# A change to a kernel

A Trainium2 kernel in raw Bass. Each change is traced through the code before it is run; then its result is given, and at the end why.

## The inputs

From the reference program:

~~~python
kernel_name = 'mk_adj_resnorm_d4_adj_r2_82d9f9'
~~~

The reference program's inputs, by name, type and shape:

~~~text
x: float32 [4096, 64]
adj: float32 [4096, 4096]
L0_gnn_weight: float32 [64, 64]
L0_gnn_bias: float32 [64]
L1_gnn_W1: float32 [64, 64]
L1_gnn_wih1: float32 [192, 64]
L1_gnn_whh1: float32 [192, 64]
L1_gnn_bih1: float32 [192]
L1_gnn_bhh1: float32 [192]
L1_gnn_W2: float32 [64, 64]
L1_gnn_wih2: float32 [192, 64]
L1_gnn_whh2: float32 [192, 64]
L1_gnn_bih2: float32 [192]
L1_gnn_bhh2: float32 [192]
L2_gnn_W: float32 [64, 64]
L3_gnn_W: float32 [64, 128]
~~~

## The kernel

This version passes the check below. Parts that the changes do not touch are left out, as marked.

~~~python
from contextlib import ExitStack
import concourse.bass as bass
from concourse import mybir
N, D = 4096, 64
P = 128
JB = N // P
GC = 512
G = N // GC
B = GC // P
Q = G // 2
JP = JB // 2
NLOAD = 16
MAX_NEIGH = 100
STEP = 128
KEEP = 127 * STEP
CUT = KEEP - MAX_NEIGH * STEP
SCALE = 256.0
GATE = 4096.0
EPS = 1e-5
ONE = 0x38
SUM_GAIN = 8
QUAD_TOTAL = SUM_GAIN * STEP * P
LAYERS = 5
EARLY = JB - 2 * B
MASKED = (6, 4, 2)
SPREAD = (3, 2, 1)
STEPS = []
for quad in range(G - 1, -1, -1):
    if quad in MASKED:
# ... lines 30 to 32 left out
NS = len(STEPS)
NM = len(MASKED)
ALU = mybir.AluOpType
ACT = mybir.ActivationFunctionType
AX = mybir.AxisListType.X
F32, F16, BF16 = mybir.dt.float32, mybir.dt.float16, mybir.dt.bfloat16
FP8, I16, U16 = mybir.dt.float8e4, mybir.dt.int16, mybir.dt.uint16
def build(nc, a):
    with ExitStack() as ctx:
        def sb(name, shape, dt=F32):
            return ctx.enter_context(nc.sbuf_tensor(name, shape, dt))
        def ps(name, shape):
            return ctx.enter_context(nc.psum_tensor(name, shape, F32))
        def sem(name):
            return ctx.enter_context(nc.semaphore(name))
        adjT = sb("adjT", [P, Q, JB, 2 * GC], FP8)
        x16 = sb("x16", [P, N], F16)
        work = sb("work", [P, 8 * GC])
        m = work[:, 0:2 * GC].rearrange("p (i c) -> p i c", i=2)
        m16 = work[:, 2 * GC:3 * GC].bitcast(F16).rearrange("p (i c) -> p i c", i=2)
        small = [work[:, 3 * GC + i * B * D:3 * GC + (i + 1) * B * D].rearrange("p (b d) -> p b d", b=B) for i in range(7)]
        wq = work[:, 0:4 * GC].bitcast(I16).rearrange("p (k c) -> p k c", k=B)
        seen = [work[:, (4 + i) * GC:(5 + i) * GC].bitcast(I16) for i in range(2)]
        seen2 = work[:, 6 * GC:7 * GC].bitcast(I16)
        dsum = [work[:, 14 * GC // 2 + i * GC // 2:14 * GC // 2 + (i + 1) * GC // 2].bitcast(U16) for i in range(2)]
        xrow = sb("xrow", [P, JB, D])
        hrow = sb("hrow", [P, JB, D])
        S = [sb(f"S{i}", [P, JB, 2 * D], F16) for i in range(2)]
        wgt = sb("wgt", [P, 2, 2, GC], I16)
        yT = sb("yT", [P, 2, GC])
        rz0 = sb("rz", [P, B, 2 * D])
        rz = [rz0[:, :, :], wgt[:, 0, :, :].rearrange("p t c -> p (t c)").bitcast(F32).rearrange("p (b d) -> p b d", b=B)]
        nn, t1, t2, ts, z, zc, sq = small
        stat = sb("stat", [P, 3, 2 * B])
        rstd = sb("rstd", [P, 2 * B])
        mhalf = sb("mhalf", [P, JB])
        ones = sb("ones", [P, GC], BF16)
        cutw = sb("cutw", [P, P], BF16)
        degsum = sb("degsum", [P, JB])
        deg1 = sb("deg1", [P, JB])
        rdeg = sb("rdeg", [P, JB])
        scaleb = sb("scaleb", [P, B])
        dinv = sb("dinv", [P, JB])
        dinvS = sb("dinvS", [P, JB])
        consts = sb("consts", [P, 3 * P + 2 * NM])
        tri = sb("tri", [P, P], BF16)
        fix = sb("fix", [P, P], BF16)
        dtmp = sb("dtmp", [P, GC], U16)
        tri_sum = sb("tri_sum", [P, P], BF16)
        fix_sum = sb("fix_sum", [P, P], BF16)
        eye8 = sb("eye8", [P, P], FP8)
        w_y = sb("w_y", [P, 4 * D])
        gate_pack = x16[:, N // 2:N].bitcast(F32)
        w_h, w_i = [gate_pack[:, 6 * D * i:6 * D * (i + 1)].rearrange("p (l c) -> p l c", l=2) for i in range(2)]
# ... lines 87 to 90 left out
        bias0 = biases[:, 0:D]
        gbias = biases[:, D:9 * D].rearrange("p (l c) -> p l c", l=2)
        brz = biases[:, 9 * D:13 * D].rearrange("p (l c) -> p l c", l=2)
        w_a16 = sb("w_a16", [P, 2, D], F16)
        w_o16 = sb("w_o16", [P, 2, 2, D], F16)
        identity = consts[:, 2 * P:3 * P]
        quad_bias = [consts[:, 3 * P + i:3 * P + i + 1] for i in range(NM)]
        tile_bias = [None] + [consts[:, 3 * P + NM + i:3 * P + NM + i + 1] for i in range(NM)]
        Y = [ps(f"Y{c}", [P, GC]) for c in range(4)]
        both = ps("both", [P, 2, B, 4 * D])
        gates = [both[:, c, :, :] for c in range(2)]
        V = [both[:, 1, 2 * c:2 * c + 2, :].rearrange("p b d -> p (b d)") for c in range(2)]
        def rowsum(odd, half):
            return gates[odd][:, 2 * half, :].rearrange("p (b d) -> p b d", d=D)
        wide = [hrow[:, 2 * B * i:2 * B * (i + 1), :] for i in range(3)]
        picked = [rz0[:, :, :], hrow[:, 6 * B:8 * B, :].rearrange("p b d -> p (b d)").rearrange("p (b c) -> p b c", c=P)]
        load = [sem(f"load{i}") for i in range(NLOAD)]
        first_tile = sem("first_tile")
        w_y_in = sem("w_y_in")
        bias0_in = sem("bias0_in")
        biases_in = sem("biases_in")
        gate_in = sem("gate_in")
        gate_prod = sem("gate_prod")
# ... lines 114 to 117 left out
        const_ready = sem("const_ready")
        bias_added = sem("bias_added")
        v_done = [sem(f"v_done{c}") for c in range(2)]
        w_ready = [sem(f"w_ready{c}") for c in range(2)]
        v_total = [sem(f"v_total{c}") for c in range(2)]
        dsum_ready = sem("dsum_ready")
        dsum_used = sem("dsum_used")
        dsum_step = sem("dsum_step")
        masked_ready = sem("masked_ready")
        masked_used = sem("masked_used")
        seen_step = sem("seen_step")
        spread_ready = sem("spread_ready")
        sum_consts = sem("sum_consts")
        deg_picked = [sem(f"deg_picked{c}") for c in range(2)]
        deg_in = sem("deg_in")
        deg_step = sem("deg_step")
        dinv_pow = sem("dinv_pow")
        dinv_ready = sem("dinv_ready")
        y_done = sem("y_done")
        y_half = sem("y_half")
        m_hi = sem("m_hi")
        m_ready = sem("m_ready")
# ... lines 140 to 149 left out
        chain = sem("chain")
        var_ready = sem("var_ready")
        rstd_ready = sem("rstd_ready")
        rows0_ready = sem("rows0_ready")
# ... lines 154 to 157 left out
        s_ready = sem("s_ready")
        stored = sem("stored")
        UNITS = [[(g * B, B) for g in range(G)] for _ in range(LAYERS)]
        UNITS[-1][-1:] = [(JB - B, B // 2), (JB - B // 2, B // 2)]
        ORDER = [
# ... lines 163 to 166 left out
        ]
        def landing(q, pair):
            return q * JP + ORDER[q].index(pair)
        def in_halves(layer, g):
            return layer in (1, 2, 3) or layer == 4 and g < G - 2
        def adj_tile(q, jb, c):
            return adjT[:, q, jb, c * GC:(c + 1) * GC]
        def bank(layer, g):
            return Y[(layer * G + g + 2) % 4] if layer else Y[g % 2]
        TURNS = {1: 16, 2: 32, 4: 48}
        CONSTS = 10
        X_PARTS = [(G - 1, G), (G - 3, G - 1), (0, G - 3)]
        X_PART = {g: i for i, (lo, hi) in enumerate(X_PARTS) for g in range(lo, hi)}
        block = ctx.enter_context(nc.Block())
        @block.sync
        def _(sp):
            for i, (lo, hi) in enumerate(X_PARTS):
                if i == 2:
                    sp.wait_ge(load[4], 16)
                sp.dma_start(xrow[:, lo * B:hi * B, :], a["xrow"][:, lo * B:hi * B, :]).then_inc(x_in[i], 16)
            sp.dma_start(bias0, a["biases"][:, 0:D].to_broadcast([P, D])).then_inc(bias0_in, 16)
            sp.wait_ge(load[3], 16)
            sp.dma_start(w_y[:, :], a["w_y"]).then_inc(w_y_in, 16)
            sp.wait_ge(load[14], 64)
            sp.dma_start(biases[:, D:13 * D], a["biases"][:, D:13 * D].to_broadcast([P, 12 * D])).then_inc(biases_in, 16)
            sp.dma_start(gate_pack, a["w_gates"]).then_inc(gate_in, 16)
            for layer in TURNS:
                for g in range(G):
                    sp.wait_ge(s_ready, layer * G + g + 1)
                    if layer == 1 and g == G // 2:
                        sp.wait_ge(gate_const, 4)
                    if layer > 1:
                        sp.wait_ge(combined, min(layer, 3) * G - G + g + 1)
                    sp.dma_start_transpose(x16[:, g * GC:(g + 1) * GC].rearrange("p (b r) -> p b r", b=B),
                                           S[layer % 2][:, g * B:(g + 1) * B, :].rearrange("p b d -> p (b d)"))\
                        .then_inc(xT_in[g], 16)
            for u, (b0, nb) in enumerate(UNITS[-1]):
                sp.wait_ge(rows_ready, 3 * G + u + 1)
                sp.dma_start(a["out"][:, b0:b0 + nb, :], xrow[:, b0:b0 + nb, :]).then_inc(stored, 16)
            sp.wait_ge(stored, 16 * len(UNITS[-1]))
        @block.gpsimd
        def _(pool):
            def root(n, blocks):
                pool.wait_ge(var_ready, n + 1)
                nc.gpsimd.tensor_tensor(rstd[:, 0:blocks], stat[:, 2, 0:blocks], mhalf[:, 0:blocks], ALU.pow)\
                    .then_inc(rstd_ready, 1)
            def split_rows(layer, g):
                blk = slice(g * B, (g + 1) * B)
                pool.wait_ge(rows_ready, (layer - 1) * G + g + 1)
                scale = dinvS[:, blk] if layer == 2 else scaleb[:, 0:B]
                pool.wait_ge(s_ready, (layer + 1) * G + g)
                rows = hrow if layer == 1 else xrow
                nc.gpsimd.tensor_tensor(ts[:, :, :], rows[:, blk, :], scale[:, :, None].to_broadcast([P, B, D]), ALU.mult)\
                    .then_inc(t_ready, 1)
                pool.wait_ge(t_ready, (layer - 1) * G + g + 1)
                pool.wait_ge(hi_ready, (layer - 1) * G + g + 1)
                s = S[(layer + 1) % 2][:, blk, :]
                nc.gpsimd.tensor_tensor(s[:, :, D:2 * D], ts[:, :, :], s[:, :, 0:D], ALU.subtract).then_inc(s_ready, 1)
            for q in range(Q):
                for n in range(JP):
                    i = q * JP + n
                    if i >= NLOAD:
                        pool.wait_ge(load[i % NLOAD], 16 * (i // NLOAD))
                    jp = ORDER[q][n]
                    if i == 0:
# ... lines 232 to 256 left out
        def _(act):
            act.dma_start(consts[:, 0:P], a["consts"][:, 0:P]).then_inc(tri_in, 16)
            act.dma_start(consts[:, P:3 * P + 2 * NM], a["consts"][:, P:3 * P + 2 * NM]).then_inc(consts_in, 16)
            def take_y(layer, g):
                e = layer * G + g
                act.wait_ge(y_done, e + 1)
                if layer == 0:
                    if g >= 2:
                        act.wait_ge(combined, g - 1)
                    nc.scalar.activation(yT[:, 0, :], Y[0][:, :], ACT.Copy).then_inc(y0_out[0], 1)
                    return
                nb = UNITS[layer][g][1]
                if in_halves(layer, g):
                    if e < G + 2:
                        act.wait_ge(combined, e - 1)
                    else:
                        act.wait_ge(y_out, e - G - 1)
                    nc.scalar.activation(yT[D:P, e % 2, :], bank(layer, g)[0:D, :], ACT.Copy, scale=1.0 / SCALE).then_inc(y_half, 1)
                else:
                    act.wait_ge(combined, e - 1)
                    nc.scalar.activation(yT[:, e % 2, 0:nb * P], bank(layer, g)[:, 0:nb * P], ACT.Copy).then_inc(y_out, 1)
            def hi_of_m(layer, g):
                e = layer * G + g
                act.wait_ge(y_out, e - G + 1)
                if e >= G + 2:
                    act.wait_ge(combined, e - 1)
                nc.scalar.activation(m16[D:P, e % 2, :], m[D:P, e % 2, :], ACT.Copy).then_inc(m_hi, 1)
            def hi_of_rows(layer, g):
                blk = slice(g * B, (g + 1) * B)
                hi = S[(layer + 1) % 2][:, blk, 0:D]
                if layer == 2:
                    act.wait_ge(t_ready, G + g + 1)
                    nc.scalar.activation(hi, ts[:, :, :], ACT.Copy).then_inc(hi_ready, 1)
                else:
                    act.wait_ge(rows_ready, (layer - 1) * G + g + 1)
                    rows = hrow if layer == 1 else xrow
                    nc.scalar.activation(hi, rows[:, blk, :], ACT.Copy, scale=SCALE).then_inc(hi_ready, 1)
            for q in range(Q):
                tiles = 0
                for s, (kind, at) in enumerate(STEPS):
                    sums = sum(step[0] == "quad" for step in STEPS[:s])
                    for c in range(2):
                        act.wait_ge(v_done[c], q * NS + s + 1)
                        if q == 0 and s == STEPS.index(("quad", MASKED[0])) and c == 0:
                            act.wait_ge(consts_in, 16)
                        if kind == "quad":
                            e = q * NM + MASKED.index(at)
                            if e >= 2:
                                act.wait_ge(masked_ready, B * (e - 1))
                            nc.scalar.activation(seen[e % 2][:, c * GC:(c + 1) * GC], V[c][:, :], ACT.Relu, bias=quad_bias[sums])\
                                .then_inc(w_ready[c], 1)
                        else:
                            nc.scalar.activation(wgt[:, c, tiles % 2, :], V[c][:, :], ACT.Relu,
                                                 **({"bias": tile_bias[sums]} if sums else {})).then_inc(w_ready[c], 1)
                    tiles += kind == "tile"
                take_y(0, 2 * q)
            def seed(layer, g):
                e = (layer - 1) * G + g
                if layer == 1 and g < 2:
                    act.wait_ge(opened, g + 1)
                    act.wait_ge(gate_const, 4)
                else:
                    act.wait_ge(n_in, e - 1)
                nc.scalar.activation(gates[g % 2][:, :, :], gbias[:, layer - 1, None, :].to_broadcast([P, B, 4 * D]), ACT.Copy)\
                    .then_inc(seeded, 1)
            def gate(layer, g):
                e = layer * G + g
                act.wait_ge(combined, e + 1)
                if e > G + 1:
                    act.wait_ge(rows_ready, e - G - 1)
                nc.scalar.activation(rz[g % 2], gates[g % 2][:, :, D:3 * D], ACT.Sigmoid, scale=1.0 / GATE)\
                    .then_inc(rz_ready, 1)
            def new(layer, g):
                act.wait_ge(n_in, (layer - 1) * G + g + 1)
                nc.scalar.activation(nn[:, :, :], t2[:, :, :], ACT.Tanh).then_inc(n_ready, 1)
            for layer in range(1, LAYERS):
# ... lines 333 to 366 left out
        def _(dve):
            steps, last = [0], [0, 0]
            def did(ins):
                steps[0] += 1
                ins.then_inc(chain, 1)
            def after():
                dve.wait_ge(chain, steps[0])
            def both_halves(step, signal=None):
                for h in range(2):
                    if last[h] > 0:
                        dve.wait_ge(chain, last[h])
                    ins = step(h)
                    if h == 1 and signal is not None:
                        ins.then_inc(signal, 1)
                    else:
                        did(ins)
                        last[h] = steps[0]
            def halves(blocks):
                return [slice(h * blocks // 2, (h + 1) * blocks // 2) for h in range(2)]
            def norm(n, z, zc, sq, dst, ready, meanwhile=None):
                H = halves(z.shape[1])
# ... lines 388 to 402 left out
                nc.vector.tensor_tensor(dst, zc, rstd[:, 0:blocks, None].to_broadcast([P, blocks, D]), ALU.mult)\
                    .then_inc(ready, 1)
            def take_y(layer, g):
                e = layer * G + g
                if layer == 0:
                    dve.wait_ge(y_done, e + 1)
                    if g >= 2:
                        dve.wait_ge(combined, g - 1)
                    nc.vector.tensor_copy(yT[:, 1, :], Y[1][:, :]).then_inc(y0_out[1], 1)
                else:
                    dve.wait_ge(y_half, e - G + 1)
                    nc.vector.scalar_tensor_tensor(out=m[D:P, e % 2, :], in0=bank(layer, g)[D:P, :], scalar=1.0 / SCALE,
                                                   in1=yT[D:P, e % 2, :], op0=ALU.mult, op1=ALU.add).then_inc(y_out, 1)
            def m_lo(e):
                dve.wait_ge(m_hi, e - G + 1)
                nc.vector.tensor_tensor(m16[0:D, e % 2, :], m[D:P, e % 2, :], m16[D:P, e % 2, :], ALU.subtract)\
                    .then_inc(m_ready, 1)
            def rows0_out(q):
                dve.wait_ge(rstd_ready, q + 1)
                nc.vector.tensor_tensor(xrow[:, 2 * q * B:(2 * q + 2) * B, :], wide[1],
                                        rstd[:, :, None].to_broadcast([P, 2 * B, D]), ALU.mult).then_inc(rows0_ready, 1)
            def rows0(q, out=True):
                pair = xrow[:, 2 * q * B:(2 * q + 2) * B, :]
                if q == 0:
                    dve.wait_ge(bias_added, 1)
                dve.wait_ge(combined, 2 * q + 2)
                both_halves(lambda h: nc.vector.tensor_tensor(wide[0][:, h * B:(h + 1) * B, :], gates[0][:, h, :].rearrange("p (b d) -> p b d", d=D),
                                                              pair[:, h * B:(h + 1) * B, :], ALU.add))
                norm(q, wide[0], wide[1], wide[2], pair if out else None, rows0_ready)
            def pick_degree(q, c):
                dve.wait_ge(v_total[c], q + 1)
                if q >= 1:
                    dve.wait_ge(deg_in, 2 * q)
                nc.vector.tensor_tensor(picked[c], V[c][:, :].rearrange("p (b c) -> p b c", c=P),
                                        identity[:, None, :].to_broadcast([P, B, P]), ALU.mult)\
                    .then_inc(deg_picked[c], 1)
            def sum_degree(q):
                for c in range(2):
                    e = 2 * q + c
                    dve.wait_ge(deg_picked[c], q + 1)
                    nc.vector.tensor_reduce(degsum[:, e * B:(e + 1) * B], picked[c], AX, ALU.add).then_inc(deg_in, 1)
            def split_rows0(q):
                blk = slice(2 * q * B, (2 * q + 2) * B)
                dve.wait_ge(rows0_ready, q + 1)
                did(nc.vector.tensor_scalar(S[1][:, blk, 0:D], xrow[:, blk, :], SCALE, None, ALU.mult))
                after()
                nc.vector.scalar_tensor_tensor(out=S[1][:, blk, D:2 * D], in0=xrow[:, blk, :], scalar=SCALE,
                                               in1=S[1][:, blk, 0:D], op0=ALU.mult, op1=ALU.subtract).then_inc(s_ready, 2)
            def sum_quad(q, quad):
                e = q * NM + MASKED.index(quad)
                i = landing(q, 2 * quad + 1)
                a4 = [adjT[:, q, quad * B + k, :].bitcast(U16) for k in range(B)]
                if e >= 2:
                    dve.wait_ge(dsum_used, e - 1)
                total = dsum[e % 2]
                dve.wait_ge(load[i % NLOAD], 16 * (i // NLOAD + 1))
                nc.vector.tensor_tensor(total, a4[3], a4[2], ALU.add).then_inc(dsum_step, 1)
                i = landing(q, 2 * quad)
                dve.wait_ge(load[i % NLOAD], 16 * (i // NLOAD + 1))
                nc.vector.tensor_tensor(dtmp[:, :], a4[1], a4[0], ALU.add).then_inc(dsum_step, 1)
                dve.wait_ge(dsum_step, 3 * e + 2)
                nc.vector.tensor_tensor(total, total, dtmp[:, :], ALU.add).then_inc(dsum_step, 1)
                dve.wait_ge(dsum_step, 3 * e + 3)
                nc.vector.tensor_scalar(total, total, 1.0 / ONE, 257.0 * ONE + 0.25, ALU.mult, ALU.add).then_inc(dsum_ready, 1)
            def spread(q, quad):
                e = q * NM + MASKED.index(quad)
                for k in SPREAD:
                    if e >= 1:
                        dve.wait_ge(masked_used, B * (e - 1) + B - k)
                    nc.vector.tensor_scalar(wq[:, k, :], adjT[:, q, quad * B + k, :], -float(STEP), None, ALU.mult)\
                        .then_inc(spread_ready, 1)
            def mask_quad(q, quad, between=None):
                e = q * NM + MASKED.index(quad)
                s = STEPS.index(("quad", quad))
                p0, a4 = seen[e % 2], [adjT[:, q, quad * B + k, :] for k in range(B)]
                def weights(k, seen_now):
                    if k in SPREAD:
                        nc.vector.tensor_tensor(wq[:, k, :], wq[:, k, :], seen_now, ALU.bitwise_and).then_inc(masked_ready, 1)
                        return
                    if e >= 1:
                        dve.wait_ge(masked_used, B * (e - 1) + B - k)
                    nc.vector.scalar_tensor_tensor(out=wq[:, k, :], in0=seen_now, scalar=0.0, in1=a4[k], op0=ALU.max, op1=ALU.mult)\
                        .then_inc(masked_ready, 1)
                def pass_tile(k, seen_now, out):
                    if k in SPREAD:
                        dve.wait_ge(spread_ready, e * len(SPREAD) + SPREAD.index(k) + 1)
                        nc.vector.tensor_tensor(out.bitcast(U16), seen_now, wq[:, k, :], ALU.add).then_inc(seen_step, 1)
                        return
                    nc.vector.scalar_tensor_tensor(out=out, in0=a4[k], scalar=-float(STEP), in1=seen_now, op0=ALU.mult, op1=ALU.add)\
                        .then_inc(seen_step, 1)
                for c in range(2):
                    dve.wait_ge(w_ready[c], q * NS + s + 1)
                if e >= 1:
                    dve.wait_ge(masked_ready, B * e)
                pass_tile(3, p0, seen2)
                weights(3, p0)
                dve.wait_ge(seen_step, 3 * e + 1)
                dve.wait_ge(masked_ready, B * e + 1)
                pass_tile(2, seen2, p0)
                weights(2, seen2)
                dve.wait_ge(seen_step, 3 * e + 2)
                dve.wait_ge(masked_ready, B * e + 2)
                if between is not None:
                    between()
                pass_tile(1, p0, seen2)
                weights(1, p0)
                dve.wait_ge(seen_step, 3 * e + 3)
                weights(0, seen2)
            nc.vector.memset(cutw[:, :], -float(CUT) / P).then_inc(const_ready, 1)
            nc.vector.memset(ones[:, :], 1.0).then_inc(const_ready, 1)
            dve.wait_ge(tri_in, 16)
            nc.vector.tensor_copy(tri[:, :], consts[:, 0:P]).then_inc(const_ready, 1)
            dve.wait_ge(consts_in, 16)
            nc.vector.tensor_copy(fix[:, :], consts[:, P:2 * P]).then_inc(const_ready, 1)
            def convert(g):
                blk = slice(g * B, (g + 1) * B)
                dve.wait_ge(x_in[X_PART[g]], 16)
                did(nc.vector.tensor_scalar(S[0][:, blk, 0:D], xrow[:, blk, :], SCALE, None, ALU.mult))
                after()
                nc.vector.scalar_tensor_tensor(out=S[0][:, blk, D:2 * D], in0=xrow[:, blk, :], scalar=SCALE,
                                               in1=S[0][:, blk, 0:D], op0=ALU.mult, op1=ALU.subtract).then_inc(s_ready, 1)
                if g == G - 1:
                    nc.vector.memset(mhalf[:, :], -0.5).then_inc(const_ready, 1)
                    nc.vector.memset(scaleb[:, :], SCALE).then_inc(const_ready, 1)
                    nc.vector.tensor_copy(eye8[:, :], consts[:, 2 * P:3 * P], saturate=False).then_inc(const_ready, 1)
                    nc.vector.scalar_tensor_tensor(out=tri_sum[:, :], in0=identity, scalar=-float(KEEP), in1=consts[:, 0:P],
                                                   op0=ALU.mult, op1=ALU.add).then_inc(sum_consts, 1)
                    nc.vector.scalar_tensor_tensor(out=fix_sum[:, :], in0=identity, scalar=float(KEEP), in1=consts[:, P:2 * P],
                                                   op0=ALU.mult, op1=ALU.add).then_inc(sum_consts, 1)
                    dve.wait_ge(sum_consts, 2)
                    for w in (tri_sum, fix_sum):
                        nc.vector.tensor_scalar(w[:, :], w[:, :], float(SUM_GAIN), None, ALU.mult).then_inc(sum_consts, 1)
            for g in range(G - 1, MASKED[1], -1):
                convert(g)
            sum_quad(0, MASKED[0])
            spread(0, MASKED[0])
            mask_quad(0, MASKED[0])
            sum_quad(0, MASKED[1])
            for g in range(MASKED[1], -1, -1):
                convert(g)
            dve.wait_ge(w_y_in, 16)
            w_o = w_y[:, 0:2 * D].rearrange("p (l c) -> p l c", l=2)
            did(nc.vector.tensor_scalar(w_o16[:, :, 0, :], w_o, SCALE, None, ALU.mult))
            after()
            nc.vector.scalar_tensor_tensor(out=w_o16[:, :, 1, :], in0=w_o, scalar=SCALE, in1=w_o16[:, :, 0, :],
                                           op0=ALU.mult, op1=ALU.subtract).then_inc(const_ready, 1)
            did(nc.vector.tensor_scalar(w_a16[:, 0, :], w_y[:, 2 * D:3 * D], SCALE, None, ALU.mult))
            after()
            nc.vector.scalar_tensor_tensor(out=w_a16[:, 1, :], in0=w_y[:, 2 * D:3 * D], scalar=SCALE, in1=w_a16[:, 0, :],
                                           op0=ALU.mult, op1=ALU.subtract).then_inc(const_ready, 1)
            nc.vector.tensor_scalar(w_y[:, 3 * D:4 * D], w_y[:, 3 * D:4 * D], 2.0 ** (127 - MAX_NEIGH) / SCALE, None,
                                    ALU.mult).then_inc(const_ready, 1)
            def gate_weights():
                dve.wait_ge(gate_in, 16)
                did(nc.vector.tensor_scalar(wx16[:, :, 0, :], w_h, GATE / SCALE, None, ALU.mult))
                after()
                nc.vector.scalar_tensor_tensor(out=wx16[:, :, 1, :], in0=w_h, scalar=GATE / SCALE, in1=wx16[:, :, 0, :],
                                               op0=ALU.mult, op1=ALU.subtract).then_inc(gate_const, 1)
                dve.wait_ge(biases_in, 16)
                nc.vector.tensor_tensor(gbias[:, :, D:3 * D], gbias[:, :, D:3 * D], brz, ALU.add).then_inc(gate_const, 1)
                dve.wait_ge(gate_const, 2)
                nc.vector.tensor_scalar(gbias[:, :, :], gbias[:, :, :], GATE, None, ALU.mult).then_inc(gate_const, 1)
                dve.wait_ge(gate_prod, 2)
                prod = gates[0][:, 2:4, 0:3 * D]
                did(nc.vector.tensor_scalar(wm16[:, :, 0, :], prod, GATE, None, ALU.mult))
                after()
                nc.vector.scalar_tensor_tensor(out=wm16[:, :, 1, :], in0=prod, scalar=GATE, in1=wm16[:, :, 0, :],
                                               op0=ALU.mult, op1=ALU.subtract).then_inc(gate_const, 1)
                dve.wait_ge(gate_const, 4)
            for q in range(Q):
                if q >= 1:
                    sum_quad(q, MASKED[0])
                    sum_quad(q, MASKED[1])
                    spread(q, MASKED[0])
                    rows0(q - 1, False)
                    mask_quad(q, MASKED[0])
                    rows0_out(q - 1)
                    split_rows0(q - 1)
                spread(q, MASKED[1])
                sum_quad(q, MASKED[2])
                mask_quad(q, MASKED[1])
                spread(q, MASKED[2])
                mask_quad(q, MASKED[2])
                if q == 0:
                    dve.wait_ge(bias0_in, 16)
                    dve.wait_ge(s_ready, G)
                    nc.vector.tensor_tensor(xrow[:, :, :], xrow[:, :, :], bias0[:, None, :].to_broadcast([P, JB, D]), ALU.add)\
                        .then_inc(bias_added, 1)
                pick_degree(q, 0)
                pick_degree(q, 1)
                take_y(0, 2 * q + 1)
                if q < Q - 1:
                    sum_degree(q)
            rows0(Q - 1)
            split_rows0(Q - 1)
            gate_weights()
            def degrees():
                sum_degree(Q - 1)
                dve.wait_ge(deg_in, G)
                nc.vector.tensor_scalar(deg1[:, :], degsum[:, :], -1.0 / STEP, 1.0 - (CUT + NM * QUAD_TOTAL) / STEP, ALU.mult, ALU.add)\
                    .then_inc(deg_step, 1)
                dve.wait_ge(deg_step, 1)
                nc.vector.reciprocal(rdeg[:, :], deg1[:, :]).then_inc(dinv_ready, 1)
            def gated(layer, g, old):
                e = layer * G + g
                if g == 0:
# ... lines 609 to 613 left out
                H = halves(B)
# ... lines 615 to 628 left out
            for layer in range(1, LAYERS):
                if layer == 2:
                    dve.wait_ge(dinv_pow, 1)
                    nc.vector.tensor_scalar(dinvS[:, :], dinv[:, :], SCALE, None, ALU.mult).then_inc(dinv_ready, 1)
                    nc.vector.tensor_scalar(rdeg[:, :], rdeg[:, :], 1.0 / SCALE, None, ALU.mult).then_inc(dinv_ready, 1)
                    dve.wait_ge(dinv_ready, 2)
                    nc.vector.tensor_scalar(dinv[:, :], dinv[:, :], 1.0 / SCALE, None, ALU.mult).then_inc(dinv_ready, 1)
                    dve.wait_ge(dinv_ready, 4)
                for g, (b0, nb) in enumerate(UNITS[layer]):
# ... lines 638 to 654 left out
                    def messages():
                        if layer == 3:
                            if g < G - 1:
                                m_lo(e + 1)
                            if g < G - 2:
                                take_y(3, g + 2)
                        elif layer == 4 and in_halves(4, g + 1):
                            take_y(4, g + 1)
# ... lines 663 to 689 left out
        def _(pe):
# ... lines 691 to 736 left out
            TILES = [jb for kind, jb in STEPS if kind == "tile"]
            def weigh(q, jb, c):
                if jb == JB - 1 and q >= 1:
                    pe.wait_ge(y0_out[c], q)
                if q == 0 and jb % B == B - 1:
                    pe.wait_ge(s_ready, G - jb // B)
                mm = nc.tensor.matmul(Y[c][:, :], S[0][:, jb, :], wgt[:, c, TILES.index(jb) % 2, :].bitcast(BF16),
                                      start=(jb == JB - 1), stop=(jb == 0), skip_group_check=True)
                if jb == 0:
                    mm.then_inc(y_done, 1)
            def weigh_masked(q, quad, k, c):
                e = q * NM + MASKED.index(quad)
                if c == 0:
                    pe.wait_ge(masked_ready, B * e + B - k)
                    if q == 0 and k == B - 1:
                        pe.wait_ge(s_ready, G - quad)
                mm = nc.tensor.matmul(Y[c][:, :], S[0][:, quad * B + k, :], wq[:, k, c * GC:(c + 1) * GC].bitcast(BF16),
                                      start=False, stop=False, skip_group_check=True)
                if c == 1:
                    mm.then_inc(masked_used, 1)
# ... lines 757 to 775 left out
            BETWEEN = (
# ... lines 777 to 797 left out
            def layer0():
                for q in range(Q):
# ... lines 800 to 824 left out
                    for c in range(2):
                        slot(q, NS, c)
                        pe.wait_ge(w_ready[c], (q + 1) * NS)
                        count(q, c, NS - 1, 1, stop=True).then_inc(v_total[c], 1)
                        weigh(q, 0, c)
                slot(Q, 0, 0)
            def product(layer, g, first, last):
# ... lines 832 to 841 left out
                for jb in range(first, last):
                    if g < 4 and jb % B == 0:
                        pe.wait_ge(s_ready, layer * G + jb // B + 1)
                    mm = nc.tensor.matmul(bank(layer, g)[:, 0:nb * P], S[layer % 2][:, jb, :], cols[:, jb, :],
                                          start=(jb == 0), stop=(jb == JB - 1), skip_group_check=True)
# ... lines 847 to 851 left out
                    mm.then_inc(y_done, 1)
            def gate_sums():
                pe.wait_ge(gate_in, 16)
                for l in range(2):
                    mm = nc.tensor.matmul(gates[0][:, 2 + l, 0:3 * D], w_m[0:D, l, :], w_i[0:D, l, :], start=True, stop=True)
                    mm.then_inc(gate_prod, 1)
            def open_gates():
                pe.wait_ge(rows0_ready, Q)
                pe.wait_ge(gate_const, 4)
                for half in range(2):
                    mm = nc.tensor.matmul(gates[0][:, 2 * half:2 * half + 2, :].rearrange("p b d -> p (b d)"), cutw[:, :],
                                          ones[:, :], start=True, stop=True)
                mm.then_inc(opened, 1)
                pe.wait_ge(deg_picked[0], Q)
                pe.wait_ge(deg_picked[1], Q)
                for c in range(2):
                    mm = nc.tensor.matmul(V[c][:, :], cutw[:, :], ones[:, :], start=True, stop=True)
                mm.then_inc(opened, 1)
# ... lines 870 to 997 left out
def kernel(x, adj, L0_gnn_weight, L0_gnn_bias, L1_gnn_W1, L1_gnn_wih1, L1_gnn_whh1, L1_gnn_bih1, L1_gnn_bhh1,
# ... lines 999 to 1002 left out
    def flat(v):
        return np.ascontiguousarray(v)
    def placed(v, axis, back=False):
        shape = v.shape
        v = v.reshape(*shape[:axis], G, GC, *shape[axis + 1:])
        quads = [np.take(v, quad, axis) for quad in range(G)]
        for quad in MASKED:
            u = quads[quad]
            u = u.reshape(*u.shape[:axis], *((B, P) if back else (P, B)), *u.shape[axis + 1:])
            quads[quad] = np.swapaxes(u, axis, axis + 1).reshape(quads[quad].shape)
        return np.stack(quads, axis).reshape(shape)
# ... lines 1014 to 1019 left out
    w_y = np.concatenate([w2, w3.T[D:2 * D], w3.T[0:D], w0], axis=1)
# ... lines 1021 to 1043 left out
    aps = {n: nc.dram_tensor(f"in_{n}", v.shape, mybir.dt.from_np(v.dtype), kind="ExternalInput").ap()
           for n, v in arrays.items()}
    aps["out"] = nc.dram_tensor("out_rows", (P, JB, D), F32, kind="ExternalOutput").ap()
# ... lines 1047 to 1052 left out
~~~

## The check

Each version is built for the chip and then run in the instruction-level simulator with its race detector on. The run must end, and the outputs must be finite and agree with the reference within bounds. A version can fail by a data race, a semaphore race, a deadlock, NaN or inf, wrong values, a read of memory that it has not written, or a refusal by the build. The simulator fills memory that was never written with NaN and refuses most reads of bytes that still belong to an earlier tile.

## Change 1, to the kernel above

~~~diff
--- before.py
+++ after.py
@@ -53,8 +53,9 @@
         small = [work[:, 3 * GC + i * B * D:3 * GC + (i + 1) * B * D].rearrange("p (b d) -> p b d", b=B) for i in range(7)]
         wq = work[:, 0:4 * GC].bitcast(I16).rearrange("p (k c) -> p k c", k=B)
         seen = [work[:, (4 + i) * GC:(5 + i) * GC].bitcast(I16) for i in range(2)]
-        seen2 = work[:, 6 * GC:7 * GC].bitcast(I16)
-        dsum = [work[:, 14 * GC // 2 + i * GC // 2:14 * GC // 2 + (i + 1) * GC // 2].bitcast(U16) for i in range(2)]
+        later = [work[:, (6 + i) * GC:(7 + i) * GC].bitcast(I16) for i in range(2)]
+        dsum = [x16[:, N // 2 + i * GC:N // 2 + (i + 1) * GC].bitcast(U16) for i in range(2)]
+        pair_sum = x16[:, N // 2 + 2 * GC:N].bitcast(U16).rearrange("p (i c) -> p i c", i=2)
         xrow = sb("xrow", [P, JB, D])
         hrow = sb("hrow", [P, JB, D])
         S = [sb(f"S{i}", [P, JB, 2 * D], F16) for i in range(2)]
@@ -68,7 +69,7 @@
         mhalf = sb("mhalf", [P, JB])
         ones = sb("ones", [P, GC], BF16)
         cutw = sb("cutw", [P, P], BF16)
-        degsum = sb("degsum", [P, JB])
+        deg_mat = sb("deg_mat", [JB, P])
         deg1 = sb("deg1", [P, JB])
         rdeg = sb("rdeg", [P, JB])
         scaleb = sb("scaleb", [P, B])
@@ -77,7 +78,6 @@
         consts = sb("consts", [P, 3 * P + 2 * NM])
         tri = sb("tri", [P, P], BF16)
         fix = sb("fix", [P, P], BF16)
-        dtmp = sb("dtmp", [P, GC], U16)
         tri_sum = sb("tri_sum", [P, P], BF16)
         fix_sum = sb("fix_sum", [P, P], BF16)
         eye8 = sb("eye8", [P, P], FP8)
@@ -103,7 +103,8 @@
         def rowsum(odd, half):
             return gates[odd][:, 2 * half, :].rearrange("p (b d) -> p b d", d=D)
         wide = [hrow[:, 2 * B * i:2 * B * (i + 1), :] for i in range(3)]
-        picked = [rz0[:, :, :], hrow[:, 6 * B:8 * B, :].rearrange("p b d -> p (b d)").rearrange("p (b c) -> p b c", c=P)]
+        deg_row = [rz0[:, :, :].rearrange("p b c -> p (b c)"), hrow[:, 6 * B:8 * B, :].rearrange("p b d -> p (b d)")]
+        deg_rows = nc.dram_tensor("deg_rows", (1, N), F32).ap()
         load = [sem(f"load{i}") for i in range(NLOAD)]
         first_tile = sem("first_tile")
         w_y_in = sem("w_y_in")
@@ -129,7 +130,9 @@
         spread_ready = sem("spread_ready")
         sum_consts = sem("sum_consts")
         deg_picked = [sem(f"deg_picked{c}") for c in range(2)]
+        row_out = [sem(f"row_out{c}") for c in range(2)]
         deg_in = sem("deg_in")
+        deg_turned = sem("deg_turned")
         deg_step = sem("deg_step")
         dinv_pow = sem("dinv_pow")
         dinv_ready = sem("dinv_ready")
@@ -187,9 +190,18 @@
             sp.dma_start(bias0, a["biases"][:, 0:D].to_broadcast([P, D])).then_inc(bias0_in, 16)
             sp.wait_ge(load[3], 16)
             sp.dma_start(w_y[:, :], a["w_y"]).then_inc(w_y_in, 16)
+            for q in range(Q):
+                for c in range(2):
+                    sp.wait_ge(deg_picked[c], q + 1)
+                    c0 = (2 * q + c) * GC
+                    sp.dma_start(deg_rows[:, c0:c0 + GC], deg_row[c][0:1, :]).then_inc(row_out[c], 16)
             sp.wait_ge(load[14], 64)
+            sp.wait_ge(dsum_used, Q * NM)
             sp.dma_start(biases[:, D:13 * D], a["biases"][:, D:13 * D].to_broadcast([P, 12 * D])).then_inc(biases_in, 16)
             sp.dma_start(gate_pack, a["w_gates"]).then_inc(gate_in, 16)
+            for c in range(2):
+                sp.wait_ge(row_out[c], 16 * Q)
+            sp.dma_start(deg_mat[:, :], deg_rows.rearrange("o (j p) -> (o j) p", p=P)).then_inc(deg_in, 16)
             for layer in TURNS:
                 for g in range(G):
                     sp.wait_ge(s_ready, layer * G + g + 1)
@@ -309,6 +321,10 @@
                             nc.scalar.activation(wgt[:, c, tiles % 2, :], V[c][:, :], ACT.Relu,
                                                  **({"bias": tile_bias[sums]} if sums else {})).then_inc(w_ready[c], 1)
                     tiles += kind == "tile"
+                act.wait_ge(v_total[0], q + 1)
+                if q >= 1:
+                    act.wait_ge(row_out[0], 16 * q)
+                nc.scalar.activation(deg_row[0][0:1, :], V[0][0:1, :], ACT.Copy).then_inc(deg_picked[0], 1)
                 take_y(0, 2 * q)
             def seed(layer, g):
                 e = (layer - 1) * G + g
@@ -432,15 +448,8 @@
             def pick_degree(q, c):
                 dve.wait_ge(v_total[c], q + 1)
                 if q >= 1:
-                    dve.wait_ge(deg_in, 2 * q)
-                nc.vector.tensor_tensor(picked[c], V[c][:, :].rearrange("p (b c) -> p b c", c=P),
-                                        identity[:, None, :].to_broadcast([P, B, P]), ALU.mult)\
-                    .then_inc(deg_picked[c], 1)
-            def sum_degree(q):
-                for c in range(2):
-                    e = 2 * q + c
-                    dve.wait_ge(deg_picked[c], q + 1)
-                    nc.vector.tensor_reduce(degsum[:, e * B:(e + 1) * B], picked[c], AX, ALU.add).then_inc(deg_in, 1)
+                    dve.wait_ge(row_out[c], 16 * q)
+                nc.vector.tensor_copy(deg_row[c][0:1, :], V[c][0:1, :]).then_inc(deg_picked[c], 1)
             def split_rows0(q):
                 blk = slice(2 * q * B, (2 * q + 2) * B)
                 dve.wait_ge(rows0_ready, q + 1)
@@ -451,26 +460,24 @@
             def sum_quad(q, quad):
                 e = q * NM + MASKED.index(quad)
                 i = landing(q, 2 * quad + 1)
-                a4 = [adjT[:, q, quad * B + k, :].bitcast(U16) for k in range(B)]
                 if e >= 2:
                     dve.wait_ge(dsum_used, e - 1)
                 total = dsum[e % 2]
-                dve.wait_ge(load[i % NLOAD], 16 * (i // NLOAD + 1))
-                nc.vector.tensor_tensor(total, a4[3], a4[2], ALU.add).then_inc(dsum_step, 1)
-                i = landing(q, 2 * quad)
-                dve.wait_ge(load[i % NLOAD], 16 * (i // NLOAD + 1))
-                nc.vector.tensor_tensor(dtmp[:, :], a4[1], a4[0], ALU.add).then_inc(dsum_step, 1)
-                dve.wait_ge(dsum_step, 3 * e + 2)
-                nc.vector.tensor_tensor(total, total, dtmp[:, :], ALU.add).then_inc(dsum_step, 1)
-                dve.wait_ge(dsum_step, 3 * e + 3)
+                for pair in (2 * quad, 2 * quad + 1):
+                    i = landing(q, pair)
+                    dve.wait_ge(load[i % NLOAD], 16 * (i // NLOAD + 1))
+                tiles = adjT[:, q, quad * B:(quad + 1) * B, :].bitcast(U16)
+                nc.vector.tensor_tensor(pair_sum[:, :, :], tiles[:, 0:2, :], tiles[:, 2:4, :], ALU.add).then_inc(dsum_step, 1)
+                dve.wait_ge(dsum_step, 2 * e + 1)
+                nc.vector.tensor_tensor(total, pair_sum[:, 0, :], pair_sum[:, 1, :], ALU.add).then_inc(dsum_step, 1)
+                dve.wait_ge(dsum_step, 2 * e + 2)
                 nc.vector.tensor_scalar(total, total, 1.0 / ONE, 257.0 * ONE + 0.25, ALU.mult, ALU.add).then_inc(dsum_ready, 1)
             def spread(q, quad):
                 e = q * NM + MASKED.index(quad)
-                for k in SPREAD:
-                    if e >= 1:
-                        dve.wait_ge(masked_used, B * (e - 1) + B - k)
-                    nc.vector.tensor_scalar(wq[:, k, :], adjT[:, q, quad * B + k, :], -float(STEP), None, ALU.mult)\
-                        .then_inc(spread_ready, 1)
+                if e >= 1:
+                    dve.wait_ge(masked_used, B * (e - 1) + B - 1)
+                nc.vector.tensor_scalar(wq[:, 1:B, :], adjT[:, q, quad * B + 1:(quad + 1) * B, :], -float(STEP), None, ALU.mult)\
+                    .then_inc(spread_ready, 1)
             def mask_quad(q, quad, between=None):
                 e = q * NM + MASKED.index(quad)
                 s = STEPS.index(("quad", quad))
@@ -485,7 +492,7 @@
                         .then_inc(masked_ready, 1)
                 def pass_tile(k, seen_now, out):
                     if k in SPREAD:
-                        dve.wait_ge(spread_ready, e * len(SPREAD) + SPREAD.index(k) + 1)
+                        dve.wait_ge(spread_ready, e + 1)
                         nc.vector.tensor_tensor(out.bitcast(U16), seen_now, wq[:, k, :], ALU.add).then_inc(seen_step, 1)
                         return
                     nc.vector.scalar_tensor_tensor(out=out, in0=a4[k], scalar=-float(STEP), in1=seen_now, op0=ALU.mult, op1=ALU.add)\
@@ -494,20 +501,17 @@
                     dve.wait_ge(w_ready[c], q * NS + s + 1)
                 if e >= 1:
                     dve.wait_ge(masked_ready, B * e)
-                pass_tile(3, p0, seen2)
+                pass_tile(3, p0, later[0])
                 weights(3, p0)
                 dve.wait_ge(seen_step, 3 * e + 1)
+                pass_tile(2, later[0], later[1])
+                weights(2, later[0])
+                dve.wait_ge(seen_step, 3 * e + 2)
                 dve.wait_ge(masked_ready, B * e + 1)
-                pass_tile(2, seen2, p0)
-                weights(2, seen2)
-                dve.wait_ge(seen_step, 3 * e + 2)
-                dve.wait_ge(masked_ready, B * e + 2)
-                if between is not None:
-                    between()
-                pass_tile(1, p0, seen2)
-                weights(1, p0)
+                pass_tile(1, later[1], p0)
+                weights(1, later[1])
                 dve.wait_ge(seen_step, 3 * e + 3)
-                weights(0, seen2)
+                weights(0, p0)
             nc.vector.memset(cutw[:, :], -float(CUT) / P).then_inc(const_ready, 1)
             nc.vector.memset(ones[:, :], 1.0).then_inc(const_ready, 1)
             dve.wait_ge(tri_in, 16)
@@ -532,26 +536,24 @@
                     dve.wait_ge(sum_consts, 2)
                     for w in (tri_sum, fix_sum):
                         nc.vector.tensor_scalar(w[:, :], w[:, :], float(SUM_GAIN), None, ALU.mult).then_inc(sum_consts, 1)
-            for g in range(G - 1, MASKED[1], -1):
-                convert(g)
-            sum_quad(0, MASKED[0])
-            spread(0, MASKED[0])
-            mask_quad(0, MASKED[0])
-            sum_quad(0, MASKED[1])
-            for g in range(MASKED[1], -1, -1):
-                convert(g)
-            dve.wait_ge(w_y_in, 16)
-            w_o = w_y[:, 0:2 * D].rearrange("p (l c) -> p l c", l=2)
-            did(nc.vector.tensor_scalar(w_o16[:, :, 0, :], w_o, SCALE, None, ALU.mult))
-            after()
-            nc.vector.scalar_tensor_tensor(out=w_o16[:, :, 1, :], in0=w_o, scalar=SCALE, in1=w_o16[:, :, 0, :],
-                                           op0=ALU.mult, op1=ALU.subtract).then_inc(const_ready, 1)
-            did(nc.vector.tensor_scalar(w_a16[:, 0, :], w_y[:, 2 * D:3 * D], SCALE, None, ALU.mult))
-            after()
-            nc.vector.scalar_tensor_tensor(out=w_a16[:, 1, :], in0=w_y[:, 2 * D:3 * D], scalar=SCALE, in1=w_a16[:, 0, :],
-                                           op0=ALU.mult, op1=ALU.subtract).then_inc(const_ready, 1)
-            nc.vector.tensor_scalar(w_y[:, 3 * D:4 * D], w_y[:, 3 * D:4 * D], 2.0 ** (127 - MAX_NEIGH) / SCALE, None,
-                                    ALU.mult).then_inc(const_ready, 1)
+            def output_weights():
+                dve.wait_ge(w_y_in, 16)
+                w_o = w_y[:, 0:2 * D].rearrange("p (l c) -> p l c", l=2)
+                did(nc.vector.tensor_scalar(w_o16[:, :, 0, :], w_o, SCALE, None, ALU.mult))
+                after()
+                nc.vector.scalar_tensor_tensor(out=w_o16[:, :, 1, :], in0=w_o, scalar=SCALE, in1=w_o16[:, :, 0, :],
+                                               op0=ALU.mult, op1=ALU.subtract).then_inc(const_ready, 1)
+                did(nc.vector.tensor_scalar(w_a16[:, 0, :], w_y[:, 2 * D:3 * D], SCALE, None, ALU.mult))
+                after()
+                nc.vector.scalar_tensor_tensor(out=w_a16[:, 1, :], in0=w_y[:, 2 * D:3 * D], scalar=SCALE, in1=w_a16[:, 0, :],
+                                               op0=ALU.mult, op1=ALU.subtract).then_inc(const_ready, 1)
+                nc.vector.tensor_scalar(w_y[:, 3 * D:4 * D], w_y[:, 3 * D:4 * D], 2.0 ** (127 - MAX_NEIGH) / SCALE, None,
+                                        ALU.mult).then_inc(const_ready, 1)
+            def add_bias():
+                dve.wait_ge(bias0_in, 16)
+                dve.wait_ge(s_ready, G)
+                nc.vector.tensor_tensor(xrow[:, :, :], xrow[:, :, :], bias0[:, None, :].to_broadcast([P, JB, D]), ALU.add)\
+                    .then_inc(bias_added, 1)
             def gate_weights():
                 dve.wait_ge(gate_in, 16)
                 did(nc.vector.tensor_scalar(wx16[:, :, 0, :], w_h, GATE / SCALE, None, ALU.mult))
@@ -569,37 +571,75 @@
                 nc.vector.scalar_tensor_tensor(out=wm16[:, :, 1, :], in0=prod, scalar=GATE, in1=wm16[:, :, 0, :],
                                                op0=ALU.mult, op1=ALU.subtract).then_inc(gate_const, 1)
                 dve.wait_ge(gate_const, 4)
-            for q in range(Q):
-                if q >= 1:
-                    sum_quad(q, MASKED[0])
-                    sum_quad(q, MASKED[1])
-                    spread(q, MASKED[0])
-                    rows0(q - 1, False)
-                    mask_quad(q, MASKED[0])
-                    rows0_out(q - 1)
-                    split_rows0(q - 1)
-                spread(q, MASKED[1])
-                sum_quad(q, MASKED[2])
-                mask_quad(q, MASKED[1])
-                spread(q, MASKED[2])
-                mask_quad(q, MASKED[2])
-                if q == 0:
-                    dve.wait_ge(bias0_in, 16)
-                    dve.wait_ge(s_ready, G)
-                    nc.vector.tensor_tensor(xrow[:, :, :], xrow[:, :, :], bias0[:, None, :].to_broadcast([P, JB, D]), ALU.add)\
-                        .then_inc(bias_added, 1)
-                pick_degree(q, 0)
-                pick_degree(q, 1)
-                take_y(0, 2 * q + 1)
-                if q < Q - 1:
-                    sum_degree(q)
+            convert(7)
+            convert(6)
+            convert(5)
+            sum_quad(0, 6)
+            spread(0, 6)
+            mask_quad(0, 6)
+            sum_quad(0, 4)
+            convert(4)
+            convert(3)
+            convert(2)
+            convert(1)
+            convert(0)
+            output_weights()
+            spread(0, 4)
+            sum_quad(0, 2)
+            mask_quad(0, 4)
+            spread(0, 2)
+            mask_quad(0, 2)
+            add_bias()
+            pick_degree(0, 1)
+            take_y(0, 1)
+            sum_quad(1, 6)
+            sum_quad(1, 4)
+            spread(1, 6)
+            rows0(0, False)
+            mask_quad(1, 6)
+            rows0_out(0)
+            split_rows0(0)
+            spread(1, 4)
+            sum_quad(1, 2)
+            mask_quad(1, 4)
+            spread(1, 2)
+            mask_quad(1, 2)
+            pick_degree(1, 1)
+            take_y(0, 3)
+            sum_quad(2, 6)
+            sum_quad(2, 4)
+            spread(2, 6)
+            rows0(1, False)
+            mask_quad(2, 6)
+            rows0_out(1)
+            split_rows0(1)
+            spread(2, 4)
+            sum_quad(2, 2)
+            mask_quad(2, 4)
+            spread(2, 2)
+            mask_quad(2, 2)
+            pick_degree(2, 1)
+            take_y(0, 5)
+            sum_quad(3, 6)
+            sum_quad(3, 4)
+            spread(3, 6)
+            rows0(2, False)
+            mask_quad(3, 6)
+            rows0_out(2)
+            split_rows0(2)
+            spread(3, 4)
+            sum_quad(3, 2)
+            mask_quad(3, 4)
+            spread(3, 2)
+            mask_quad(3, 2)
+            pick_degree(3, 1)
+            take_y(0, 7)
             rows0(Q - 1)
             split_rows0(Q - 1)
             gate_weights()
             def degrees():
-                sum_degree(Q - 1)
-                dve.wait_ge(deg_in, G)
-                nc.vector.tensor_scalar(deg1[:, :], degsum[:, :], -1.0 / STEP, 1.0 - (CUT + NM * QUAD_TOTAL) / STEP, ALU.mult, ALU.add)\
+                dve.wait_ge(deg_turned, 1)
+                nc.vector.tensor_scalar(deg1[:, :], gates[0][:, 0, 0:JB], -1.0 / STEP, 1.0 - (CUT + NM * QUAD_TOTAL) / STEP, ALU.mult, ALU.add)\
                     .then_inc(deg_step, 1)
                 dve.wait_ge(deg_step, 1)
                 nc.vector.reciprocal(rdeg[:, :], deg1[:, :]).then_inc(dinv_ready, 1)
@@ -855,9 +895,14 @@
                 for l in range(2):
                     mm = nc.tensor.matmul(gates[0][:, 2 + l, 0:3 * D], w_m[0:D, l, :], w_i[0:D, l, :], start=True, stop=True)
                     mm.then_inc(gate_prod, 1)
+                pe.wait_ge(deg_in, 16)
+                pe.wait_ge(rows0_ready, Q)
+                nc.tensor.matmul(gates[0][:, 0, 0:JB], deg_mat[:, :], identity[0:JB, 0:JB], start=True, stop=True)\
+                    .then_inc(deg_turned, 1)
             def open_gates():
                 pe.wait_ge(rows0_ready, Q)
                 pe.wait_ge(gate_const, 4)
+                pe.wait_ge(deg_step, 1)
                 for half in range(2):
                     mm = nc.tensor.matmul(gates[0][:, 2 * half:2 * half + 2, :].rearrange("p b d -> p (b d)"), cutw[:, :],
                                           ones[:, :], start=True, stop=True)
~~~

### Trace

1. The hunks in order.
 - `seen2` becomes `later[0..1]` at `work[6GC:8GC]`. `dsum` moves to `x16[2048:3072]`, and `pair_sum` takes `x16[3072:4096]`.
 - `degsum` becomes `deg_mat [32,128]`, and `dtmp` goes.
 - `picked` becomes `deg_row`, with a DRAM `deg_rows`. New semaphores: `row_out[2]` and `deg_turned`.
 - SP stores the degree rows, waits `dsum_used` 12, then loads biases, gate weights and `deg_mat`.
 - ACT copies row 0 of `V[0]`; DVE copies row 0 of `V[1]`.
 - `sum_quad` uses two adds, `spread` one instruction, and `mask_quad` rotates its buffers differently.
 - The DVE layer-0 loop is unrolled.
 - `degrees` reads `gates[0][:,0,0:32]`. `gate_sums` gains a transposing matmul, and `open_gates` waits `deg_step`.

2. `later[1]` covers the f32 range 3584:4096 of `work`, exactly the old `dsum`. `wq` ends at 2048 and `seen` at 3072. `small` starts at 1536 and ends at 3328, so it overlaps as before, but its users belong to layers 1 and up. In x16, each `dsum[i]` has 512 two-byte elements and `pair_sum` has 2 by 512. They are disjoint and fill the upper half. SBUF shrinks overall.

3. Could `gate_pack` overwrite a live sum? It is the same upper half. The old e-th sum waits `dsum_used` at e-1 before reusing the slot of e-2, so the count is one per quad and the last of 12 quads gives 12 = Q*NM. SP waits for exactly that. `pair_sum` reads finish before `dsum_ready`, which precedes PE's use. Transposes into x16 follow on the same SP queue: g<4 write the lower half, and g>=4 wait `gate_const` 4. Closed.

4. `sum_quad`, e=0: the first add writes `pair_sum`, step 1; wait 1; the second writes `total`, step 2; wait 2; then the scale. At e=1 the waits are 3 and 4, at e=11 they are 23 and 24. The next `pair_sum` write comes after the wait that proved the second add finished. Both landings are awaited before the single read. Slices `[:,0:2]` and `[:,2:4]` of the bitcast [P,4,512] give 0+2 and 1+3. The four-tile sum is at most 4*0x3838 = 57568, exact in fp32 and within U16.

5. `spread` writes k=1..3 at once. The latest PE reader is k=1, the third of the quad, so the wait `B*(e-1)+3` covers all three; at e=1 it is 3, at e=11 it is 43. `spread_ready` now rises once per quad and is awaited at e+1. Calls run e=0,1,...,11 in order, each after its quad's `sum_quad`, which waited for the tiles.

6. `mask_quad`: pass 3 reads `p0` and writes `later[0]`; `weights(3)` reads `p0`. After `seen_step` 3e+1, pass 2 reads `later[0]` and writes `later[1]`. Are earlier readers of those two finished? The entry wait `masked_ready` 4e covers the previous weights, and the previous `seen_step` 3e wait covers the passes. Then `seen_step` 3e+2 closes the read of `later[1]`, and `masked_ready` 4e+1 shows `weights(3,p0)` is done before pass 1 overwrites `p0`. After 3e+3, `weights(0,p0)` reads it. That read is new: ACT refills the same `seen` slot at e+2 after `masked_ready >= B*(e+1)`, precisely the fourth weight of e. For e=0 that is 4. Closed.

7. Is row 0 the same value as the diagonal? Formerly column b*128+p was read at partition p, and `degrees` used one affine formula for every p. A degree for any adjacency requires the combined weight column to be -STEP for every source row, at every p. `cutw` is uniform, and `tri_sum + fix_sum` cancels KEEP. The completed total is therefore equal on all rows, and row 0 carries all 512 columns.

8. `deg_row[0]` aliases `rz0` (512 floats), unused in layer 0. `deg_row[1]` is hrow blocks 24..31, while `wide` ends at block 24. For q=0 there is no wait; for q=1 the writer waits `row_out[c]` 16, for q=3 48. SP stores (q,c) only after `deg_picked[c] >= q+1`, so each semaphore has one DMA in flight. Offsets run 0,512,...,3584. The DRAM read waits 64 on both, and full increments mean landed data. `deg_mat[j,p]` is column j*128+p.

9. ACT reads the bank of `V[0]` after `v_total[0]`. PE issues that after `w_ready[0] >= (q+1)*NS`, already signalled by ACT, so no cycle arises. The refill of V is left out; the semaphore names and per-q counts of `deg_picked` are kept. DVE reads the other V bank.

10. The transpose: lhsT [32,128] and rhs identity [32,32], both fp32 in SBUF from partition 0, output [128,32] in one PSUM bank. `gate_sums` already uses fp32 operands. Identity bytes: DVE waited `consts_in` before `rows0_ready`, which PE waits on. Bank 0 of `gates[0]` was last read by `rows0(3)`, closed by `rows0_ready` 4. `gate_weights` reads bank 1 meanwhile. The DVE read in `degrees` is followed by `deg_step`, awaited before `open_gates` rewrites bank 0. DVE reads only one PSUM input.

11. Can the new waits form a cycle? `gate_prod` is incremented before the `deg_in` and `rows0_ready` waits, so `gate_weights` proceeds. SP reaches `deg_mat` after all picks and `dsum_used` 12, which layer 0 supplies. PE then waits for `rows0(3)`, needing `combined` 8. The call place of `gate_sums` is left out; a call before the last layer-0 combine would hang.

12. `open_gates` needs `degrees` to have run on DVE, whose call is also left out. In the old code its `picked[0]` read in `rz0` had to precede ACT's sigmoid into `rz0`, which waits `combined` 9. So `degrees` stood before a DVE instruction feeding combine(1,0), hence before `gated(1,0)`. That makes a cycle unlikely without excluding one built from products of layer 1. Later overwrites of `rz0` and `hrow` follow `opened`, and so the row stores.

13. The unrolled list matches the old loops: converts 7,6,5, then 4 to 0; q=1..3 keep two sums, spread, rows0, mask, rows0_out, split. `const_ready` keeps its increments. The list ends with `pick_degree(3,1)` and `take_y(0,7)`.

14. No printed line gives a fault. The riskiest new access is the degree transpose into `gates[0]` bank 0, closed by `rows0_ready, Q` before and `deg_step, 1` after. The residual risk is a hang from the unseen call places of `gate_sums` and `degrees`. The forecast is a pass.

Verdict before the run: it passes the check (chance of passing: 81 in 100).

### Result

The version passed the check.

## Why change 1 passed

A near version failed with a data race:

~~~text
PsumBankConflict: PSUM bank conflict (core 0): DVE READ(both) and the earlier PE WRITE(both) both use PSUM bank 5, partitions 0-31, and nothing orders them: the earlier instruction is PE instruction #759 and engine DVE is only synchronized with PE instructions through #758.
Prior Instruction I-4242 :  PE Matmult wait:S[deg_in]>=16 out=[dt.float32@both_set+960:[[2048, 128], [1, 32]]] in=[dt.float32@consts_set+256:[[390, 32], [1, 32]], dt.float32@deg_mat_set:[[128, 32], [1, 128]]] start_tensor_calc=True stop_tensor_calc=True tile_size=(32, 128) tile_position=(0, 0)  update:S[deg_turned]++1
[cut]
~~~

From that version to this one:

~~~diff
--- before.py
+++ after.py
@@ -640,5 +640,5 @@
             def degrees():
                 dve.wait_ge(deg_turned, 1)
-                nc.vector.tensor_scalar(deg1[:, :], gates[0][:, 3, 3 * D:3 * D + JB], -1.0 / STEP, 1.0 - (CUT + NM * QUAD_TOTAL) / STEP, ALU.mult, ALU.add)\
+                nc.vector.tensor_scalar(deg1[:, :], gates[0][:, 0, 0:JB], -1.0 / STEP, 1.0 - (CUT + NM * QUAD_TOTAL) / STEP, ALU.mult, ALU.add)\
                     .then_inc(deg_step, 1)
                 dve.wait_ge(deg_step, 1)
@@ -897,5 +897,6 @@
                     mm.then_inc(gate_prod, 1)
                 pe.wait_ge(deg_in, 16)
-                nc.tensor.matmul(gates[0][:, 3, 3 * D:3 * D + JB], deg_mat[:, :], identity[0:JB, 0:JB], start=True, stop=True)\
+                pe.wait_ge(rows0_ready, Q)
+                nc.tensor.matmul(gates[0][:, 0, 0:JB], deg_mat[:, :], identity[0:JB, 0:JB], start=True, stop=True)\
                     .then_inc(deg_turned, 1)
             def open_gates():
~~~

The change could break most easily at the new matmul that turns `deg_mat` in `gate_sums`, which writes PSUM that DVE also reads. Its output is now `gates[0][:, 0, 0:JB]`, in the first bank of `gates[0]`. DVE's `rows0` reads that bank. `pe.wait_ge(rows0_ready, Q)` puts the reads of all four `rows0` calls before the write. `deg_turned` then orders the write before `degrees`, and `pe.wait_ge(deg_step, 1)` orders the read in `degrees` before `open_gates` overwrites the bank.

The near version wrote at `both` element 960 = 3 * 256 + 192, byte 3840, in the second 2 KiB bank of `both`, which the message calls bank 5. `gate_weights` reads `prod = gates[0][:, 2:4, 0:3 * D]` from that bank after only `gate_prod` 2. The turning matmul follows those increments. This agrees with DVE being synchronized through PE #758 while the matmul is #759. The likely read is one of the two on `prod`; the printed part of the message does not give the DVE instruction. The columns are disjoint, but the bank is shared. The passing version uses the other bank, so the unordered pair is gone.

The deciding rule is that two engines must be ordered on one PSUM bank and quadrant even at different columns. It stands on the PSUM page of the Trainium skill, and the message enforces it.

The trace in hindsight. The forecast was right. Step 10 decided it: it put the turned output in bank 0 of `gates[0]`, noted that `gate_weights` reads bank 1 meanwhile, and closed both sides with `rows0_ready` 4 and the wait on `deg_step`. Step 7 rested partly on the left-out `count`, step 9 left the V refill open, and steps 11 and 12 rested on the unprinted call places of `gate_sums` and `degrees`. The pass settles for the simulator that those placements do not deadlock, that no race on V is reported, and that row 0 gives values within the bounds. It shows nothing about a chip run.

To carry over. When a small matmul result is placed in spare columns of a PSUM tensor, work out its 2 KiB bank and check every other engine's access to that bank for an order, including reads of disjoint columns released by an earlier matmul's semaphore.
